# A change to a kernel

A Trainium2 kernel in raw Bass. Each change is traced through the code before it is run; then its result is given, and at the end why.

## The inputs

The reference program's inputs, by name, type and shape:

~~~text
L0_attn_hidden_states: float32 [8, 512, 128]
L0_attn_Wq: float32 [128, 128]
L0_attn_Wk: float32 [128, 128]
L0_attn_Wv: float32 [128, 128]
L0_attn_Wg: float32 [128, 128]
L0_attn_Wo: float32 [128, 128]
L0_attn_lepe_w: float32 [128, 1, 5]
L0_attn_lepe_b: float32 [128]
L0_ffn_shared_gate: float32 [256, 128]
L0_ffn_shared_up: float32 [256, 128]
L0_ffn_shared_down: float32 [128, 256]
L0_ffn_gate_w: float32 [8, 128, 256]
L0_ffn_up_w: float32 [8, 128, 256]
L0_ffn_down_w: float32 [8, 256, 128]
L0_ffn_router_w: float32 [8, 128]
L0_ffn_routing_bias: float32 [8]
~~~

## The kernel

This version passes the check below. Parts that the changes do not touch are left out, as marked.

~~~python
from contextlib import ExitStack
import numpy as np
import concourse.bass as bass
from concourse import mybir
P = 128
ALU = mybir.AluOpType
ACT = mybir.ActivationFunctionType
AX = mybir.AxisListType
F32 = mybir.dt.float32
F32R = mybir.dt.float32r
BF16 = mybir.dt.bfloat16
I32 = mybir.dt.int32
B, S, D = 8, 512, 128
T = S // P
NH, DK = 8, 16
E = 8
I = 256
HALVES = I // P
GU = 2 * I
EW = 2 * GU + I
TAPS = 5
PAD = TAPS // 2
VW = D + 2
EPS = 1e-5
LN_LINKS = 3
ROUTE_LINKS = 15
PLACE_LINKS = 6
NA = 5
GROUPS = (((1,0),(1,1),),((1,2),(1,3),(1,4),),((1,5),(1,6),(1,7),),((3,0),(3,1),),((3,2),(3,3),(3,4),),((3,5),(3,6),),((3,7),),)
NG = len(GROUPS)
XT, XB, HB, YB, GB, YG, ROOMS, POOL = 6, 5, 4, 3, 3, 3, 2, 4
PACE, HOP, NEAR = 160, 14, 10
HOP_PE, ADDRESS = 20, 11
LOADED, COLD = 4, 340
WARM = 20
LETTERS = "".join(chr(c) for c in range(35, 126) if c not in (39, 92))
URGENCY = (
# ... lines 38 to 55 left out
BLANK = 2 * T * D
def blocks(g):
    return 2 * T * len(GROUPS[g]) + E - 1
def pairs(g):
    return (blocks(g) + 1) // 2
def width(g, n):
    return min(2, blocks(g) - 2 * n)
def tiles(g):
    return T * len(GROUPS[g])
ROOM = max(blocks(g) for g in range(NG)) * P
LOADS = ([(("x", 0), 256, 1), (("squares",), 128, 1), (("router",), 4, 1), (("x", 1), 256, 1), (("tables",), 52, 1),
# ... lines 67 to 69 left out
def group_of(l, b):
    return next(g for g, members in enumerate(GROUPS) if (l, b) in members)
class Plan:
    def __init__(self):
        self.ops, self.line = {}, {}
        self.pair, self.first_pair = [], {}
        for g in range(NG):
            self.first_pair[g] = len(self.pair)
            self.pair += [(g, n) for n in range(pairs(g))]
        self.describe()
        self.search()
    UNORDERED = ("front", "silu", "hid", "sdown", "add", "out", "scatter", "gather")
    def op(self, key, engine, length, *needs, lands=0):
        needs = [n for n in needs if n]
        if engine and key[0] not in self.UNORDERED:
            line = key[:2] if len(key) > 2 and key[0] != "tap" else key[:1]
            if line in self.line:
                needs.append(self.line[line])
            self.line[line] = key
        self.ops[key] = (engine, length, needs, lands)
    def describe(self):
        op = self.op
        at, channel = 72, 0
        for key, kb, transfers in LOADS:
# ... lines 94 to 130 left out
            free += tuple(("scatter", g, n) for n in range(2 * tiles(g)))
# ... lines 132 to 139 left out
    def shared(self, l, b):
        op = self.op
        for half in range(HALVES):
            u = ("S", l, b, half)
            first = ("logits", l, b) if half == 0 else ("front", ("S", l, b, 0), 0)
            self.unit(u, ("lo", l, b), ("cut_shared_lo",), first)
            self.gated(u)
        op(("sdown", l, b), "PE", 182, ("hid", ("S", l, b, 1)))
        op(("add", l, b, "shared"), "DVE", 60, ("sdown", l, b))
    def unit(self, u, *needs, halves=2):
        if halves == 2:
            self.op(("front", u, 1), "PE", 73, *needs)
            needs = (("front", u, 1),)
        self.op(("front", u, 0), "PE", 73, *needs)
    def gated(self, u):
        self.op(("silu", u), "ACT", 50, ("front", u, 0))
        self.op(("hid", u), "DVE", 60, ("silu", u))
# ... lines 157 to 184 left out
    def experts(self, g):
        op = self.op
        done = [("store", self.first_pair[g] + n) for n in range(pairs(g))]
        for l, b in GROUPS[g]:
            for n in range(2 * T):
                op(("gather", l, b, n), "POOL", 126, *done, lands=200)
                done = [("gather", l, b, n)]
            op(("add", l, b, "first"), "DVE", 106, ("gather", l, b, 2 * T - 1), ("weigh", g))
            op(("add", l, b, "second"), "DVE", 106, ("add", l, b, "first"))
    def routed(self, r, g, n):
        op, u = self.op, ("R", r)
        def back(name, steps, *more):
            return (name, r - steps, *more) if r >= steps else None
        scattered = [("scatter", g, m) for m in range(2 * tiles(g))] if n == 0 else [("load", r - 1)]
# ... lines 199 to 214 left out
        def last(name):
            return (name, b - 1) if b else None
# ... lines 217 to 247 left out
    HELD = {"turn": "lo", "logits": "bias", "count": "based", "kv": "mask", "den": "invert", "spread": "rden_bc", "num": "attend", "project": "attended",
            "pair_turn": "pair_lo", "hidden_turn": "hT_copy", "down": "y_copy", "sdown": "add"}
    BETWEEN = ("pair_turn", "hidden_turn", "down", "regs", "pair_hi", "pair_lo", "silu", "hid", "hT_copy", "y_copy",
# ... lines 251 to 285 left out
    ROUTING = ("clamp", "sigmoid", "inverse", "probs", "best", "second", "choose", "count", "based", "place", "table",
               "weigh")
    def freed(self, n):
        u = self.units[n]
        if u[0] == "R":
            return ("hid", u), ("hid", u)
        if u[0] == "S":
            return ("hid", u), ("hid", u)
        b = u[1]
        return {"Q": (("q_cos", b), ("q_sin", b)), "VG": (("vT", b), ("og", b)), "KV": (("v_tok", b), ("v_tok", b))}[u[2]]
    def hop(self, key):
        return HOP_PE if self.ops[key][0] == "PE" else HOP
    def family(self, key):
        return (key[0], *key[1][0:3]) if key[0] in ("front", "silu", "hid") else key[0:3]
    def search(self):
        serial = {key: n for n, key in enumerate(self.ops)}
        families = list(dict.fromkeys(self.family(key) for key, o in self.ops.items() if o[0]))
        shift = {f: (LETTERS.index(c) - 44) / 10 for f, c in zip(families, URGENCY, strict=True)}
        self.schedule({key: (self.urgency(key) + shift[self.family(key)], self.stage(key), serial[key])
                       for key, o in self.ops.items() if o[0]})
    def schedule(self, rank):
# ... lines 307 to 321 left out
        for key, o in ops.items():
# ... lines 323 to 326 left out
        def finish(key):
            for user in users.get(key, ()):
                missing[user] -= 1
                if missing[user] == 0:
                    admit(user)
        def admit(key):
            engine, length, needs, lands = ops[key]
            t = 0
            for n in needs:
                o = ops[n]
                t = max(t, end[n] + (o[3] + self.hop(n) if o[0] != engine else 6))
            if engine is None:
                start[key], end[key] = 0, 0
                finish(key)
            else:
                ready_at[key] = t
                waiting.add(key)
        def after(key):
            return end[key] + ops[key][3] + self.hop(key) if key in end else None
# ... lines 346 to 384 left out
        def settle(key, t):
            name = key[0]
            if name == "front" and (key[2] == 1 or (*key[0:2], 1) not in ops):
                self.units.append(key[1])
                if key[1][0] in "RS":
                    self.hidden.append(key[1])
            if name in count:
                count[name] += 1
            if name == "sdown":
                self.shared_order.append(key[1:3])
            if name in self.HELD:
                i = min((i for i in range(POOL) if not bank[i] or after(bank[i]) is not None),
# ... lines 397 to 400 left out
            if name == "hi":
# ... lines 402 to 407 left out
                xt[i] = ("front", ("A", b, "VG") if l == 2 else ("S", l, b, 1), 0)
            if name == "gather" and key[3] == 0:
                i = min((i for i in range(YG) if not yg[i] or after(yg[i]) is not None),
                        key=lambda i: after(yg[i]) if yg[i] else 0)
# ... lines 412 to 414 left out
        for key in list(ops):
            if missing[key] == 0 and key not in end and key not in waiting:
                admit(key)
        while waiting:
            near = {}
            for key in waiting:
# ... lines 421 to 424 left out
                t = max(t, ready_at[key], free[engine])
                if key[0] in ("scatter", "gather"):
                    t = max(t, last_move + PACE)
                near.setdefault(engine, []).append((t, key))
            best = None
            for engine, candidates in near.items():
# ... lines 431 to 446 left out
            free[engine] = end[key]
            if key[0] in ("scatter", "gather"):
                last_move = t
            self.order[engine].append(key)
            finish(key)
        return True
    def through(self, key):
        t = self.start[key]
        return tuple(sum(1 for u in self.units if self.end.get(("front", u, j), t) + HOP <= t) for j in (1, 0))
def build(nc, x, wq, wqp, wk, wv, wg, wo, lepe_w, lepe_b, sgate, sup, sdown, gate_w, up_w, down_w,
          router, cos_f, sin_f, cos_t, sin_t, blockmask, headmask, tables, squares, out):
    plan = Plan()
# ... lines 459 to 463 left out
    with ExitStack() as ctx:
        def sb(name, shape, dt=F32):
            return ctx.enter_context(nc.sbuf_tensor(name, shape, dt))
        def ps(name, shape=(P, 512)):
            return ctx.enter_context(nc.psum_tensor(name, list(shape), F32))
        def sem(name):
            return ctx.enter_context(nc.semaphore(name))
# ... lines 471 to 480 left out
        QQ, KV, VG = slice(0, 2 * D), slice(2 * D, 4 * D), slice(3 * D, 5 * D)
# ... lines 482 to 486 left out
        NBMAX = ROOM // P
# ... lines 488 to 494 left out
        X = sb("X", [P, B, T, D])
        xn = sb("xn", [P, B, T, D])
        xt_hi = [sb(f"xt_hi{i}", [P, S], F32R) for i in range(XT)]
        xt_lo = [sb(f"xt_lo{i}", [P, S], F32R) for i in range(XT)]
# ... lines 499 to 501 left out
        minus_half = sb("minus_half", [P, T])
        groups = range(NG)
        wsel = [sb(f"wsel{g}", [P, 2, tiles(g)]) for g in groups]
        onehot = [sb(f"onehot{g}", [P, 2, tiles(g), E]) for g in groups]
        chosen = [sb(f"chosen{g}", [P, tiles(g) + 1, E], BF16) for g in groups]
        places = [sb(f"places{g}", [P, 2, tiles(g)], I32) for g in groups]
        offsets = [sb(f"offsets{g}", [P, blocks(g)], I32) for g in groups]
        TMAX = max(tiles(g) for g in groups)
        L_of = [sb(f"L{i}", [P, TMAX, E]) for i in range(2)]
        L = [L_of[g % 2][:, 0:tiles(g)] for g in groups]
# ... lines 512 to 537 left out
        sorted_rows = [nc.dram_tensor(f"x_sorted{i}", [ROOM, D], F32).ap() for i in range(ROOMS)]
        x_sorted = [sorted_rows[g % ROOMS][0:blocks(g) * P] for g in groups]
        y_sorted = [nc.dram_tensor(f"y_sorted{g}", [blocks(g) * P, D], F32).ap() for g in groups]
        x_loaded = [sem(f"x_loaded{b}") for b in range(B)]
# ... lines 542 to 550 left out
        earlier_done, half_set, ones_set, pads_set = sem("earlier_done"), sem("half_set"), sem("ones_set"), sem("pads_set")
        half_ready, gu_ready, silu_done, h_done = sem("half_ready"), sem("gu_ready"), sem("silu_done"), sem("h_done")
        xb_loaded = [sem(f"xb_loaded{i}") for i in range(XB)]
        y_stored = [sem(f"y_stored{i}") for i in range(YB)]
# ... lines 555 to 560 left out
        xn_done = {l: sem(f"xn_done{l}") for l in (1, 2, 3)}
        xnT_ready = {l: sem(f"xnT_ready{l}") for l in (1, 2, 3)}
        xt_hi_done = {l: sem(f"xt_hi_done{l}") for l in (1, 2, 3)}
        xt_lo_done = {l: sem(f"xt_lo_done{l}") for l in (1, 2, 3)}
        logits_ready = {l: sem(f"logits_ready{l}") for l in (1, 3)}
        bias_link = {l: sem(f"bias_link{l}") for l in (1, 3)}
        logits_read = {l: sem(f"logits_read{l}") for l in (1, 3)}
        clamped = sem("clamped")
        sig_done = sem("sig_done")
        route_link = sem("route_link")
        chosen_done = sem("chosen_done")
        weigh_link = sem("weigh_link")
        counts_ready = sem("counts_ready")
        counts_read = sem("counts_read")
        place_link = sem("place_link")
        pick_link = sem("pick_link")
        places_done = sem("places_done")
        offsets_done = sem("offsets_done")
        scattered = [sem(f"scattered{g}") for g in groups]
        gathered = [sem(f"gathered{b}") for b in range(B)]
        q_cos_done, q_sin_done, q_rot_done = sem("q_cos_done"), sem("q_sin_done"), sem("q_rot_done")
        k_copied, k_link, k_rot_done = sem("k_copied"), sem("k_link"), sem("k_rot_done")
        vT_done, v_tok_done, og_done = sem("vT_done"), sem("v_tok_done"), sem("og_done")
        kv_ready, kv_bd_done, den_ready, den_link = sem("kv_ready"), sem("kv_bd_done"), sem("den_ready"), sem("den_link")
        rden_done, widened, rbc_ready, rbc_done = (sem(n) for n in ("rden_done", "widened", "rbc_ready", "rbc_done"))
        conv0_done, conv_link, num_ready, att_done = sem("conv0_done"), sem("conv_link"), sem("num_ready"), sem("att_done")
        o_sum_done, oT_done, proj_ready = sem("o_sum_done"), sem("oT_done"), sem("proj_ready")
        stored = sem("stored")
        def wait(eng, s, value):
            if value > 0:
                eng.wait_ge(s, value)
        class Once:
            def __init__(self, eng):
                self.eng, self.reached = eng, {}
            def wait_ge(self, s, value):
                if value > self.reached.get(s, 0):
                    self.reached[s] = value
                    self.eng.wait_ge(s, value)
        def update(l, b, step):
            if step == "attention":
                return 4
            done = sorted(("first", "second", "shared"), key=lambda s: plan.start["add", l, b, s])
            return (0 if l == 1 else 4) + done.index(step) + 1
        def freed(n):
            u = units[n]
            if u[0] == "R":
                return (h_done, nth_hidden[u] + 1), (h_done, nth_hidden[u] + 1)
            if u[0] == "S":
                return (h_done, nth_hidden[u] + 1), (h_done, nth_hidden[u] + 1)
            b = u[1]
            return {"Q": ((q_cos_done, b + 1), (q_sin_done, b + 1)), "VG": ((vT_done, b + 1), (og_done, b + 1)),
                    "KV": ((v_tok_done, b + 1), (v_tok_done, b + 1))}[u[2]]
        def bank(u):
            return gu[nth_unit[u] % 2]
        def misc(*key):
            return pool_ps[plan.misc[key]]
        def run(engine, stages):
            for name, *key in plan.order[engine]:
                stages[name](*key)
        block = ctx.enter_context(nc.Block())
        aw_raw, router_raw = raw_attn[:, 0:NA * D], raw_attn[:, NA * D:]
        @block.sync
        def _(sp):
            once = Once(sp)
            def load_x(b):
                sp.dma_start(X[:, b], x[b].rearrange("(t p) d -> p t d", p=P)).then_inc(x_loaded[b], 16)
            def load(r):
                g, n = plan.pair[r]
                if n == 0:
                    once.wait_ge(scattered[g], 16 * 2 * tiles(g))
                wait(once, xbt_ready, r - XB + 1)
                k = width(g, n)
                sp.dma_start(xb[r % XB][:, 0:k], x_sorted[g][2 * n * P:(2 * n + k) * P].rearrange(
                    "(j p) d -> p j d", p=P)).then_inc(xb_loaded[r % XB], 16)
            def store(r):
                g, n = plan.pair[r]
                once.wait_ge(y_copied, r + 1)
                k = width(g, n)
                sp.dma_start(y_sorted[g][2 * n * P:(2 * n + k) * P].rearrange("(j p) d -> p j d", p=P),
                             ys[r % YB][:, 0:k]).then_inc(y_stored[r % YB], 16)
            def store_out(b):
                once.wait_ge(updated[b], 7)
                sp.dma_start(out[b].rearrange("(t p) d -> p t d", p=P), X[:, b]).then_inc(stored, 16)
            def blank(i):
                if i == 0:
                    once.wait_ge(zero_set, 1)
                zeros = yg[YG - 1][:].rearrange("p k t d -> p (k t d)")
                rows = sorted_rows[i].rearrange("(p n) d -> p (n d)", p=P)
                for at in range(0, ROOM, BLANK):
                    n = min(BLANK, ROOM - at)
                    sp.dma_start(rows[:, at:at + n], zeros[:, 0:n]).then_inc(blanked[i], 16)
# ... lines 652 to 684 left out
        def _(pe):
            once = Once(pe)
            held = {}
            def take(bank, done, value):
                if bank in held:
                    once.wait_ge(*held[bank])
                held[bank] = (done, value)
            def product3(dst, w_h, w_l, m_h, m_l, start, stop):
                pe.matmul(dst, w_h, m_h, start=start, stop=False)
                pe.matmul(dst, w_l, m_h, start=False, stop=False)
                return pe.matmul(dst, w_h, m_l, start=False, stop=stop)
            expert = {}
            def find_experts(r):
                g, n = plan.pair[r]
                if n == 0:
                    once.wait_ge(offsets_done, g + 1)
                end = min(n + LOADED, pairs(g))
                _, found = nc.values_load_multi_w_load_instructions(
                    offsets[g][0:1, 2 * n:min(2 * end, blocks(g))], engines=[mybir.EngineType.PE],
                    min_val=0, max_val=(E - 1) * EW, skip_runtime_bounds_check_because=(
                        "the first of the E bases is zero, so of E bases 1 to E lie at or under a block's first row"))
                for i in range(end - n):
                    expert[r + i] = found[2 * i:2 * i + 2]
            def pair_turn(r):
                once.wait_ge(xb_loaded[r % XB], 16 * (r // XB + 1))
                m = plan.misc["pair_turn", r]
                take(m, xbt_lo_done, r + 1)
                for j in range(width(*plan.pair[r])):
                    mm = pe.transpose(pool_ps[m][:, j * P:(j + 1) * P], xb[r % XB][:, j], ident)
                mm.then_inc(xbt_ready, 1)
            def front(u, j):
# ... lines 716 to 718 left out
                if u[0] == "R":
# ... lines 720 to 723 left out
                    at, v = slice(j * P, (j + 1) * P), expert[r][j]
                    hi = w_flat[:, bass.ds(v, GU)].bitcast(F32R)
                    lo = w_flat[:, bass.ds(v + GU, GU)].bitcast(F32R)
                    pe.matmul(dst[:, j], xbt_hi[r % 2][:, at], hi, start=True, stop=False)
                    pe.matmul(dst[:, j], xbt_lo[r % 2][:, at], hi, start=False, stop=False)
# ... lines 729 to 737 left out
                else:
# ... lines 739 to 748 left out
                    else:
                        base_col = (QQ if which == "Q" else VG).start
                        at = slice(base_col + j * D, base_col + (j + 1) * D)
                        mm = product3(dst[:, j], aw_hi[:, at], aw_lo[:, at], m_hi[:], m_lo[:], True, True)
                mm.then_inc(gu_ready if j == 0 else half_ready, 1)
            def hidden_turn(r):
                n = nth_hidden["R", r]
                once.wait_ge(h_done, n + 1)
                m = plan.misc["hidden_turn", r]
                take(m, hT_done, r + 1)
                for q in range(HALVES * width(*plan.pair[r])):
                    mm = pe.transpose(pool_ps[m][:, q * P:(q + 1) * P], hs[n % HB][:, q * P:(q + 1) * P], ident)
                mm.then_inc(hT_ready, 1)
            def down(r):
                once.wait_ge(hT_done, r + 1)
                m = plan.misc["down", r]
                take(m, y_copied, r + 1)
                dst = pool_ps[m]
                for j in range(width(*plan.pair[r])):
                    for half in range(HALVES):
                        at = (2 * j + half) * P
                        mm = pe.matmul(dst[:, j * D:(j + 1) * D], hT[r % 2][:, at:at + P],
                                       w_flat[:, bass.ds(expert[r][j] + 2 * GU + half * D, D)],
                                       start=half == 0, stop=half == 1)
                mm.then_inc(y_ready, 1)
            def shared_down(l, b):
                once.wait_ge(h_done, nth_hidden["S", l, b, 1] + 1)
                m = plan.misc["sdown", l, b]
                take(m, updated[b], update(l, b, "shared"))
                for t in range(T):
                    for half in range(HALVES):
                        n = nth_hidden["S", l, b, half]
                        mm = pe.matmul(pool_ps[m][:, t * D:(t + 1) * D], hs[n % HB][:, t * P:(t + 1) * P],
                                       swd[:, half * D:(half + 1) * D], start=half == 0, stop=half == 1)
                mm.then_inc(shared_ready, 1)
            def multiply_ones(m, n):
                for _ in range(n):
                    pe.matmul(pool_ps[m][:].rearrange("p (t n) -> p t n", t=T), ones_bf[:],
                              ones_bf[:].rearrange("p (o n) -> p o n", o=1).to_broadcast([P, T, P]), start=True, stop=True)
            def xn_turn(l, b):
                once.wait_ge(xn_done[l], b + 1)
                once.wait_ge(squares_loaded, 16)
                m = plan.misc["turn", l, b]
                take(m, xt_lo_done[l], b + 1)
                for t in range(T):
                    mm = pe.transpose(pool_ps[m][:, t * P:(t + 1) * P], xn[:, b, t], ident)
                mm.then_inc(xnT_ready[l], 1)
                if (l, b) == (1, 0):
                    multiply_ones((m + 1) % POOL, WARM // 2)
# ... lines 798 to 810 left out
            def count(g):
# ... lines 812 to 815 left out
                take(m, counts_read, g + 1)
                dst, n, c = pool_ps[m], tiles(g), chosen[g]
                pe.matmul(dst[:, 0:(n + 1) * E], earlier_bf[:], c[:].rearrange("p t e -> p (t e)"),
                          start=True, stop=False)
# ... lines 820 to 823 left out
            def kv(b):
                once.wait_ge(k_rot_done, b + 1)
                once.wait_ge(v_tok_done, b + 1)
                m = plan.misc["kv", b]
                take(m, kv_bd_done, b + 1)
                for t in range(T):
                    mm = pe.matmul(pool_ps[m][:, 0:VW], k_rot[:, t, :], v_tok[:, t, :], start=t == 0, stop=t == T - 1)
                mm.then_inc(kv_ready, 1)
            def denominators(b):
                once.wait_ge(kv_bd_done, b + 1)
                once.wait_ge(q_rot_done, b + 1)
                m = plan.misc["den", b]
                take(m, den_link, b + 1)
                for t in range(T):
                    mm = pe.matmul(pool_ps[m][:, t * NH:(t + 1) * NH], q_rot[:, t * P:(t + 1) * P], ks_bd[:],
                                   start=True, stop=True)
                mm.then_inc(den_ready, 1)
            def spread(b):
                once.wait_ge(widened, b + 1)
                m = plan.misc["spread", b]
                take(m, rbc_done, b + 1)
                wide = rden_wide[:].rearrange("p n d -> p (n d)")
                for t in range(T):
                    mm = pe.transpose(pool_ps[m][:, t * P:(t + 1) * P], wide[:, t * P:(t + 1) * P], ident)
                mm.then_inc(rbc_ready, 1)
            def numerators(b):
                once.wait_ge(kv_bd_done, b + 1)
                once.wait_ge(q_rot_done, b + 1)
                m = plan.misc["num", b]
                take(m, att_done, b + 1)
                pe.matmul(pool_ps[m][:], kv_bd[:], q_rot, start=True, stop=True).then_inc(num_ready, 1)
            def out_project(b):
                once.wait_ge(oT_done, b + 1)
                m = plan.misc["project", b]
                take(m, updated[b], 4)
                for t in range(T):
                    mm = pe.matmul(pool_ps[m][:, t * D:(t + 1) * D], oT[:, t * P:(t + 1) * P], wo_sb[:],
                                   start=True, stop=True)
                mm.then_inc(proj_ready, 1)
# ... lines 863 to 869 left out
        def _(act):
            once = Once(act)
            def copy(dst, src, ready, value, done, *free):
                once.wait_ge(ready, value)
                for s, n in free:
                    wait(once, s, n)
                nc.scalar.activation(dst, src, ACT.Copy).then_inc(done, 1)
            def y_copy(r):
                once.wait_ge(y_ready, r + 1)
                wait(once, y_stored[r % YB], 16 * (r // YB))
                n = width(*plan.pair[r]) * D
                nc.scalar.activation(ys[r % YB][:].rearrange("p j d -> p (j d)")[:, 0:n], misc("down", r)[:, 0:n],
                                     ACT.Copy).then_inc(y_copied, 1)
            def pair_hi(r):
                once.wait_ge(xbt_ready, r + 1)
                if r >= 2:
                    once.wait_ge(gu_ready, nth_unit["R", r - 2] + 1)
                n = width(*plan.pair[r]) * P
                nc.scalar.activation(xbt_hi[r % 2][:, 0:n], misc("pair_turn", r)[:, 0:n], ACT.Copy).then_inc(xbt_hi_done, 1)
            def silu(u):
                n = nth_hidden[u]
                once.wait_ge(gu_ready, nth_unit[u] + 1)
                wait(once, h_done, n - GB + 1)
                if u[0] == "R":
                    k = width(*plan.pair[u[1]])
                    src, dst = bank(u)[:, 0:k, 0:I], gs[n % GB][:].rearrange("p (j i) -> p j i", j=2)[:, 0:k]
                else:
                    src, dst = bank(u)[:, 0], gs[n % GB][:]
                nc.scalar.activation(dst, src, ACT.Silu).then_inc(silu_done, 1)
            def hT_copy(r):
                once.wait_ge(hT_ready, r + 1)
                wait(once, y_ready, r - 1)
                n = width(*plan.pair[r]) * I
                nc.scalar.activation(hT[r % 2][:, 0:n], misc("hidden_turn", r)[:, 0:n], ACT.Copy).then_inc(hT_done, 1)
            def round_xn(l, b):
                free = ()
                if plan.xt_before[l, b]:
                    free = ((gu_ready, nth_unit[plan.xt_before[l, b]] + 1),)
                copy(xt_hi[plan.xt_of[l, b]][:], misc("turn", l, b)[:], xnT_ready[l], b + 1, xt_hi_done[l], *free)
            def normalize(l, b, part):
                if part == 0:
                    once.wait_ge(shift_done[l], b + 1)
                    if l > 1:
                        once.wait_ge(xnT_ready[l - 1], b + 1)
                    if l == 2:
                        g = group_of(1, b)
                        once.wait_ge(scattered[g], 16 * 2 * tiles(g))
                for t in (2 * part, 2 * part + 1):
                    ins = nc.scalar.activation(xn[:, b, t], X[:, b, t], ACT.Identity, bias=shifts[:, l, b, t:t + 1],
                                               scale=rstd[:, l, b, t:t + 1])
                if part == 1:
                    ins.then_inc(xn_done[l], 1)
            def sigmoids(g):
                n = tiles(g)
                once.wait_ge(clamped, g + 1)
                nc.scalar.activation(pt[:, 0, 0:n], neg[:, 0:n], ACT.Silu)
                nc.scalar.activation(pt[:, 1, 0:n], pos[:, 0:n], ACT.Tanh, scale=0.5).then_inc(sig_done, 1)
            def keys(b):
                u = ("A", b, "KV")
                copy(k_tok, bank(u).rearrange("p j (t w d) -> p (j t) w d", t=2, w=2)[:, :, 0], gu_ready,
                     nth_unit[u] + 1, k_copied, (k_link, 2 * b), (w_lo_done, E))
            def values(b):
                u = ("A", b, "KV")
                copy(v_tok[:, :, 0:D], bank(u).rearrange("p j (t w d) -> p (j t) w d", t=2, w=2)[:, :, 1], gu_ready,
                     nth_unit[u] + 1, v_tok_done, (kv_ready, b), (pads_set, 1))
            def values_T(b):
                u = ("A", b, "VG")
                once.wait_ge(gu_ready, nth_unit[u] + 1)
                wait(once, conv_link, 4 * (b - 1))
                wait(once, att_done, b - 1)
                once.wait_ge(pads_set, 1)
                nc.scalar.activation(vT[b % 2][:, PAD:PAD + S], bank(u)[:, 0], ACT.Copy,
                                     accum_out=vsum[b % 2][:]).then_inc(vT_done, 1)
            def out_gate(b):
                u = ("A", b, "VG")
                copy(ogate[b % 2][:], bank(u)[:, 1], gu_ready, nth_unit[u] + 1, og_done, (oT_done, b - 1))
            def first_tap(b):
                once.wait_ge(vT_done, b + 1)
                wait(once, o_sum_done, b)
                if b == 0:
                    once.wait_ge(const_loaded, 144)
                nc.scalar.activation(conv, vT[b % 2][:, 0:S], ACT.Identity, bias=tap_bias[:, 0:1],
                                     scale=taps[:, 0:1]).then_inc(conv0_done, 1)
            def widen(b):
                copy(rden_wide[:], rden[:].rearrange("p (n o) -> p n o", o=1).to_broadcast([P, T * NH, DK]), rden_done,
                     b + 1, widened, (rbc_ready, b))
            def spread_rden(b):
                copy(rden_bc, misc("spread", b)[:], rbc_ready, b + 1, rbc_done, (att_done, b), (shared_lo_done, 1))
            def cut_weights(e):
                once.wait_ge(w_loaded[e // 2], 64)
                nc.scalar.activation(w[:, e, 0:GU].bitcast(F32R), raw[:, e], ACT.Copy).then_inc(w_hi_done, 1)
            def cut_router():
                once.wait_ge(router_loaded, 16)
                nc.scalar.activation(router_cut[:, 0], router_raw, ACT.Copy).then_inc(router_hi_done, 1)
            def cut_shared():
                once.wait_ge(shared_loaded, 48)
                nc.scalar.activation(sw_hi[:], raw[:, E], ACT.Copy).then_inc(shared_hi_done, 1)
            def cut_earlier():
                once.wait_ge(squares_loaded, 16)
                nc.scalar.activation(earlier_bf[:], earlier_raw, ACT.Copy).then_inc(earlier_done, 1)
            def cut_attn():
                once.wait_ge(attn_loaded, 80)
                nc.scalar.activation(aw_hi[:], aw_raw, ACT.Copy).then_inc(attn_hi_done, 1)
            run("ACT", {"cut_router": cut_router, "cut_shared": cut_shared, "cut_earlier": cut_earlier,
                        "cut_w": cut_weights, "cut_attn": cut_attn, "norm": normalize, "hi": round_xn,
                        "sigmoid": sigmoids, "pair_hi": pair_hi, "silu": silu, "hT_copy": hT_copy, "y_copy": y_copy,
                        "k_tok": keys, "v_tok": values, "vT": values_T, "og": out_gate, "conv0": first_tap,
                        "widen": widen, "rden_bc": spread_rden})
        @block.gpsimd
        def _(pool):
            once = Once(pool)
            def root(l, b):
                once.wait_ge(ln_link[l], (b + 1) * LN_LINKS)
                nc.gpsimd.tensor_tensor(rstd[:, l, b], ve[:, l, b], minus_half[:], ALU.pow).then_inc(rstd_done[l], 1)
            def pace(*key):
                half_through, through = plan.through(key)
                wait(once, half_ready, half_through)
                wait(once, gu_ready, through)
            def scatter(g, n):
                t, k = n // 2, n % 2
                l, b = GROUPS[g][t // T]
                once.wait_ge(xn_done[l], b + 1)
                once.wait_ge(places_done, g + 1)
                if n == 0 and g < ROOMS:
                    once.wait_ge(blanked[g], 16 * -(-ROOM // BLANK))
                if n == 0 and g >= ROOMS:
                    once.wait_ge(xbt_ready, first_pair[g - ROOMS] + pairs(g - ROOMS))
                pace("scatter", g, n)
                nc.gpsimd.indirect_dma_start(
                    x_sorted[g], bass.IndirectOffsetOnAxis(places[g][:, k, t:t + 1], 0),
                    xn[:, b, t % T], None).then_inc(scattered[g], 16)
            def gather(l, b, n):
                g = group_of(l, b)
                k, t = n // T, n % T
                slot = plan.yg_of[l, b]
                if n == 0:
                    last = first_pair[g] + pairs(g) - 1
                    for i in range(YB):
                        once.wait_ge(y_stored[i], 16 * ((last - i) // YB + 1))
                    old = plan.yg_before[l, b]
                    if old:
                        once.wait_ge(updated[old[1]], update(*old, "second"))
                    elif slot == YG - 1:
                        for i in range(ROOMS):
                            once.wait_ge(blanked[i], 16 * -(-ROOM // BLANK))
                at = GROUPS[g].index((l, b)) * T + t
                pace("gather", l, b, n)
                nc.gpsimd.indirect_dma_start(
                    yg[slot][:, k, t], None, y_sorted[g],
                    bass.IndirectOffsetOnAxis(places[g][:, k, at:at + 1], 0)).then_inc(gathered[b], 16)
            nc.gpsimd.memset(ones_bf[:], 1.0).then_inc(ones_set, 1)
            nc.gpsimd.memset(minus_half[:], -0.5).then_inc(half_set, 1)
            nc.gpsimd.memset(yg[YG - 1][:], 0.0).then_inc(zero_set, 1)
            nc.gpsimd.memset(vT[0][:], 0.0)
            nc.gpsimd.memset(vT[1][:], 0.0)
            nc.gpsimd.memset(v_tok[:], 1.0).then_inc(pads_set, 1)
            once.wait_ge(half_set, 1)
            run("POOL", {"root": root, "scatter": scatter, "gather": gather})
        @block.vector
        def _(dve):
            once = Once(dve)
            v = nc.vector
            def link(s, n):
                wait(once, s, n)
            def pair_lo(r):
                once.wait_ge(xbt_hi_done, r + 1)
                if r >= 2:
                    once.wait_ge(gu_ready, nth_unit["R", r - 2] + 1)
                n = width(*plan.pair[r]) * P
                v.tensor_tensor(xbt_lo[r % 2][:, 0:n], misc("pair_turn", r)[:, 0:n], xbt_hi[r % 2][:, 0:n].bitcast(F32),
                                ALU.subtract).then_inc(xbt_lo_done, 1)
# ... lines 1041 to 1049 left out
                if u[0] == "R":
                    k = width(*plan.pair[u[1]])
                    v.tensor_tensor(hs[n % HB][:].rearrange("p (j i) -> p j i", j=2)[:, 0:k],
                                    gs[n % GB][:].rearrange("p (j i) -> p j i", j=2)[:, 0:k], bank(u)[:, 0:k, I:GU],
                                    ALU.mult).then_inc(h_done, 1)
                else:
                    v.tensor_tensor(hs[n % HB][:], gs[n % GB][:], bank(u)[:, 1], ALU.mult).then_inc(h_done, 1)
            def flat(ap):
                return ap.rearrange("p t d -> p (t d)")
            def add(l, b, step):
                if step == "shared":
                    once.wait_ge(shared_ready, nth_shared[l, b] + 1)
                    wait(once, updated[b], update(l, b, "shared") - 1)
                    v.scalar_tensor_tensor(out=flat(X[:, b]), in0=misc("sdown", l, b)[:], scalar=0.5, in1=flat(X[:, b]),
                                           op0=ALU.mult, op1=ALU.add).then_inc(updated[b], 1)
                    return
                g, k = group_of(l, b), ("first", "second").index(step)
                if k == 0:
                    once.wait_ge(gathered[b], 16 * 2 * T * (1 if l == 1 else 2))
                    once.wait_ge(weigh_link, 3 * (g + 1))
                wait(once, updated[b], update(l, b, step) - 1)
                at = GROUPS[g].index((l, b)) * T
                for t in range(T):
                    ins = v.scalar_tensor_tensor(out=X[:, b, t], in0=yg[plan.yg_of[l, b]][:, k, t],
                                                 scalar=wsel[g][:, k, at + t:at + t + 1], in1=X[:, b, t],
                                                 op0=ALU.mult, op1=ALU.add)
                ins.then_inc(updated[b], 1)
            def bn_stats(l, b):
                if l == 1:
                    once.wait_ge(x_loaded[b], 16)
                else:
                    once.wait_ge(updated[b], 3 if l == 2 else 4)
                for t in range(T):
                    ins = v.bn_stats(stats[:, l, t], X[:, b, t, :])
                ins.then_inc(ln_link[l], 1)
            def moments(l, b):
                m = mv[:, l, b]
                once.wait_ge(ln_link[l], b * LN_LINKS + 1)
                for t in range(T):
                    ins = v.bn_aggr(m[:, t, :], stats[:, l, t])
                ins.then_inc(ln_link[l], 1)
                once.wait_ge(ln_link[l], b * LN_LINKS + 2)
                v.tensor_scalar(ve[:, l, b], m[:, :, 1], EPS, None, ALU.add).then_inc(ln_link[l], 1)
            def shift(l, b):
                once.wait_ge(rstd_done[l], b + 1)
                v.scalar_tensor_tensor(out=shifts[:, l, b], in0=mv[:, l, b, :, 0], scalar=-1.0, in1=rstd[:, l, b],
                                       op0=ALU.mult, op1=ALU.mult).then_inc(shift_done[l], 1)
            def cut_xn(l, b):
                once.wait_ge(xt_hi_done[l], b + 1)
                i = plan.xt_of[l, b]
                if plan.xt_before[l, b]:
                    once.wait_ge(gu_ready, nth_unit[plan.xt_before[l, b]] + 1)
                v.tensor_tensor(xt_lo[i][:], misc("turn", l, b)[:], xt_hi[i][:].bitcast(F32),
                                ALU.subtract).then_inc(xt_lo_done[l], 1)
            def biased(l, b):
                g = group_of(l, b)
                t0 = GROUPS[g].index((l, b)) * T
                halves = misc("logits", l, b)[:, 0:2 * T * E].rearrange("p (t r e) -> p t r e", t=T, r=2)
                rows = L[g][:, t0:t0 + T]
                once.wait_ge(logits_ready[l], b + 1)
                once.wait_ge(tables_loaded, 16)
                v.tensor_tensor(rows, halves[:, :, 0],
                                rbias_sb.rearrange("p (o e) -> p o e", o=1).to_broadcast([P, T, E]),
                                ALU.add).then_inc(bias_link[l], 1)
                once.wait_ge(bias_link[l], b + 1)
                v.tensor_tensor(rows, rows, halves[:, :, 1], ALU.add).then_inc(logits_read[l], 1)
            def each_tile(ap, n):
                return ap.rearrange("p (t o) -> p t o", o=1).to_broadcast([P, n, E])
            def each_expert(ap, n):
                return ap.rearrange("p (o e) -> p o e", o=1).to_broadcast([P, n, E])
            def clamp(g):
                n = tiles(g)
                for l, b in GROUPS[g]:
                    once.wait_ge(logits_read[l], b + 1)
                v.tensor_scalar(neg[:, 0:n], L[g], -1.0, None, ALU.min)
                v.tensor_scalar(pos[:, 0:n], L[g], -1.0, None, ALU.max).then_inc(clamped, 1)
            def inverse(g):
                n = tiles(g)
                once.wait_ge(clamped, g + 1)
                v.reciprocal(pt[:, 2, 0:n], neg[:, 0:n]).then_inc(route_link, 1)
            def probabilities(g):
                n, at, s = tiles(g), g * ROUTE_LINKS, route_link
                once.wait_ge(sig_done, g + 1)
                link(s, at + 1)
# ... lines 1134 to 1142 left out
            def best(g, k):
                n, at, s = tiles(g), g * ROUTE_LINKS + 4 + 6 * k, route_link
                src, rise = (pr, rest)[k][:, 0:n], each_expert(rising_sb, n)
                if k == 1:
# ... lines 1147 to 1159 left out
            def choose(g):
                n = tiles(g)
                once.wait_ge(route_link, (g + 1) * ROUTE_LINKS)
                v.memset(chosen[g][:, n], 0.0)
                v.tensor_tensor(chosen[g][:, 0:n], onehot[g][:, 0], onehot[g][:, 1],
                                ALU.add).then_inc(chosen_done, 1)
            def weigh(g):
                n, s = tiles(g), weigh_link
                once.wait_ge(route_link, g * ROUTE_LINKS + 11)
                v.tensor_tensor(psum2[:, 0:n], m_top[:, 0, 0:n], m_top[:, 1, 0:n], ALU.add).then_inc(s, 1)
                link(s, 3 * g + 1)
                v.reciprocal(psum2[:, 0:n], psum2[:, 0:n]).then_inc(s, 1)
                link(s, 3 * g + 2)
                v.scalar_tensor_tensor(out=wsel[g][:], in0=m_top[:, :, 0:n], scalar=0.5,
                                       in1=psum2[:, 0:n].rearrange("p (o t) -> p o t", o=1).to_broadcast([P, 2, n]),
                                       op0=ALU.mult, op1=ALU.mult).then_inc(s, 1)
            def based(g):
                n, at, s = tiles(g), g * PLACE_LINKS, place_link
                counts = misc("count", g)[:, 0:(n + 1) * E].rearrange("p (t e) -> p t e", e=E)
                once.wait_ge(counts_ready, g + 1)
# ... lines 1180 to 1190 left out
            def place(g):
                n, s = tiles(g), pick_link
                once.wait_ge(counts_read, g + 1)
                v.tensor_tensor(sel_f[:, :, 0:n], onehot[g][:],
                                place_f[:, 0:n].rearrange("p (o t) e -> p o t e", o=1).to_broadcast([P, 2, n, E]),
                                ALU.mult).then_inc(s, 1)
                link(s, 2 * g + 1)
                v.tensor_reduce(spot_f[:, :, 0:n], sel_f[:, :, 0:n], AX.X, ALU.add).then_inc(s, 1)
                link(s, 2 * g + 2)
                v.tensor_copy(places[g][:], spot_f[:, :, 0:n]).then_inc(places_done, 1)
            def table(g):
                nb, at, s = blocks(g), g * PLACE_LINKS, place_link
                link(s, at + 4)
                v.tensor_tensor(reached[:, 0:nb], each_tile(rows_sb[:, 0:nb], nb), each_expert(base[:], nb),
                                ALU.is_ge).then_inc(s, 1)
                link(s, at + 5)
                v.tensor_reduce(nexp[:, 0:nb], reached[:, 0:nb], AX.X, ALU.add).then_inc(s, 1)
                link(s, at + 6)
                v.tensor_scalar(offsets[g][:], nexp[:, 0:nb], -1.0, float(EW), ALU.add,
                                ALU.mult).then_inc(offsets_done, 1)
            def q_cos(b):
                u = ("A", b, "Q")
                once.wait_ge(gu_ready, nth_unit[u] + 1)
                wait(once, q_rot_done, b)
                if b == 0:
                    once.wait_ge(const_loaded, 144)
                    once.wait_ge(w_lo_done, E)
                v.tensor_tensor(qc, bank(u)[:, 0], cosf[:], ALU.mult).then_inc(q_cos_done, 1)
            def q_sin(b):
                u = ("A", b, "Q")
                once.wait_ge(gu_ready, nth_unit[u] + 1)
                wait(once, q_rot_done, b)
                if b == 0:
                    once.wait_ge(const_loaded, 144)
                    once.wait_ge(w_lo_done, E)
                v.tensor_tensor(qs, bank(u)[:, 1], sinf[:], ALU.mult).then_inc(q_sin_done, 1)
            def add_tap(b, j):
                if j == 1:
                    once.wait_ge(conv0_done, b + 1)
                else:
                    once.wait_ge(conv_link, (TAPS - 1) * b + j - 1)
                v.scalar_tensor_tensor(out=conv, in0=vT[b % 2][:, j:j + S], scalar=taps[:, j:j + 1], in1=conv,
                                       op0=ALU.mult, op1=ALU.add).then_inc(conv_link, 1)
            half = DK // 2
            def heads(ap, a, b):
                return ap.rearrange("p t (h d) -> p t h d", h=NH)[:, :, :, a:b]
            def angles(ap, a, b):
                return ap[:].rearrange("p t (o d) -> p t o d", o=1)[:, :, :, a:b].to_broadcast([P, T, NH, b - a])
            def rope_cos(b):
                once.wait_ge(k_copied, b + 1)
                wait(once, kv_ready, b)
                v.tensor_tensor(heads(k_rot[:], 0, DK), heads(k_tok, 0, DK), angles(cost, 0, DK), ALU.mult)
            def rope_sin(b):
                v.tensor_tensor(heads(ks_, 0, half), heads(k_tok, half, DK), angles(sint, 0, half),
                                        ALU.mult).then_inc(k_link, 1)
                v.tensor_tensor(heads(ks_, half, DK), heads(k_tok, 0, half), angles(sint, half, DK),
                                        ALU.mult).then_inc(k_link, 1)
            def rope_add(b):
                once.wait_ge(k_link, 2 * b + 2)
                v.tensor_tensor(k_rot[:], k_rot[:], ks_, ALU.add).then_inc(k_rot_done, 1)
            def add_q(b):
                once.wait_ge(q_cos_done, b + 1)
                once.wait_ge(q_sin_done, b + 1)
                wait(once, num_ready, b)
                v.tensor_tensor(q_rot, qc, qs, ALU.add).then_inc(q_rot_done, 1)
            def cut_weights(e):
                once.wait_ge(w_hi_done, e + 1)
                v.tensor_tensor(w[:, e, GU:2 * GU].bitcast(F32R), raw[:, e], w[:, e, 0:GU],
                                        ALU.subtract).then_inc(w_lo_done, 1)
            def mask_kv(b):
                src = misc("kv", b)
                once.wait_ge(kv_ready, b + 1)
                wait(once, num_ready, b)
                v.tensor_tensor(kv_bd[:], src[:, 0:D], bmask[:], ALU.mult)
                v.tensor_scalar(ks_bd[:], hmask[:], src[:, D:D + 1], None, ALU.mult).then_inc(kv_bd_done, 1)
            def invert(b):
                once.wait_ge(den_ready, b + 1)
                v.tensor_scalar(den[:], misc("den", b)[:, 0:T * NH], float(S), None, ALU.add).then_inc(den_link, 1)
                once.wait_ge(den_link, b + 1)
                wait(once, widened, b)
                v.reciprocal(rden[:], den[:]).then_inc(rden_done, 1)
            def attend(b):
                once.wait_ge(num_ready, b + 1)
                once.wait_ge(rbc_done, b + 1)
                once.wait_ge(vT_done, b + 1)
                wait(once, oT_done, b)
                v.scalar_tensor_tensor(out=att, in0=misc("num", b)[:], scalar=vsum[b % 2][:, 0:1], in1=rden_bc,
                                       op0=ALU.add, op1=ALU.mult).then_inc(att_done, 1)
            def apply_gate(b):
                once.wait_ge(att_done, b + 1)
                once.wait_ge(conv_link, 4 * b + 4)
                v.tensor_tensor(att, att, conv, ALU.add).then_inc(o_sum_done, 1)
                once.wait_ge(o_sum_done, b + 1)
                once.wait_ge(og_done, b + 1)
                wait(once, proj_ready, b)
                v.tensor_tensor(oT, att, ogate[b % 2][:], ALU.mult).then_inc(oT_done, 1)
            def add_attention(b):
                once.wait_ge(proj_ready, b + 1)
                once.wait_ge(updated[b], 3)
                v.tensor_tensor(flat(X[:, b]), misc("project", b)[:], flat(X[:, b]), ALU.add).then_inc(updated[b], 1)
            def cut_router():
                once.wait_ge(router_hi_done, 1)
                v.tensor_tensor(router_cut[:, 1], router_raw, router_cut[:, 0].bitcast(F32),
                                ALU.subtract).then_inc(router_lo_done, 1)
            def cut_shared():
                once.wait_ge(shared_hi_done, 1)
                v.tensor_tensor(sw_lo[:], raw[:, E], sw_hi[:].bitcast(F32), ALU.subtract).then_inc(shared_lo_done, 1)
            def cut_attn():
                once.wait_ge(attn_hi_done, 1)
                v.tensor_tensor(aw_lo[:], aw_raw, aw_hi[:].bitcast(F32), ALU.subtract).then_inc(attn_lo_done, 1)
# ... lines 1301 to 1309 left out
def shape_constants():
# ... lines 1311 to 1318 left out
    return {
        "cos_f": np.ascontiguousarray(np.tile(cos, (1, NH)).T), "sin_f": np.ascontiguousarray(np.tile(sin, (1, NH)).T),
# ... lines 1321 to 1328 left out
def kernel(**inputs):
# ... lines 1330 to 1346 left out
    for name, array in arrays.items():
        named[f"{name}_dram"] = np.ascontiguousarray(array)
        args[name] = nc.dram_tensor(f"{name}_dram", array.shape, F32, kind="ExternalInput").ap()
    args["out"] = nc.dram_tensor("out_dram", [B, S, D], F32, kind="ExternalOutput").ap()
# ... lines 1351 to 1354 left out
~~~

## The check

Each version is built for the chip and then run in the instruction-level simulator with its race detector on. The run must end, and the outputs must be finite and agree with the reference within bounds. A version can fail by a data race, a semaphore race, a deadlock, NaN or inf, wrong values, a read of memory that it has not written, or a refusal by the build. The simulator fills memory that was never written with NaN and refuses most reads of bytes that still belong to an earlier tile. The race detector takes semaphore waits and drains, with what follows from them, as order. Queue order serves between TensorE's matmuls and transposes, except in the row-tile case below; on another engine it does not order a compute instruction's write after an earlier compute instruction's read, whatever the distance. It also counts as data races, when nothing orders them, two engines on one PSUM bank and 32-partition quadrant, reads included; two matmuls from different row tiles of one tiling mode into one bank and quadrant; and two Pool instructions in which different Q7 cores both read or both write the same 16 partitions, the cores being counted from each operand's start partition. A wait on an engine's compute instruction covers its earlier compute instructions. Most reads of SBUF or PSUM bytes last written under another tensor's name are refused, padding included.

## Change 1, to the kernel above

~~~diff
--- before.py
+++ after.py
@@ -576,8 +576,8 @@
         pick_link = sem("pick_link")
         places_done = sem("places_done")
         offsets_done = sem("offsets_done")
-        scattered = [sem(f"scattered{g}") for g in groups]
-        gathered = [sem(f"gathered{b}") for b in range(B)]
+        scattered = [[sem(f"scattered{g}_{i}") for i in range(2)] for g in groups]
+        gathered = [[sem(f"gathered{b}_{i}") for i in range(2)] for b in range(B)]
         q_cos_done, q_sin_done, q_rot_done = sem("q_cos_done"), sem("q_sin_done"), sem("q_rot_done")
         k_copied, k_link, k_rot_done = sem("k_copied"), sem("k_link"), sem("k_rot_done")
         vT_done, v_tok_done, og_done = sem("vT_done"), sem("v_tok_done"), sem("og_done")
@@ -627,7 +627,8 @@
             def load(r):
                 g, n = plan.pair[r]
                 if n == 0:
-                    once.wait_ge(scattered[g], 16 * 2 * tiles(g))
+                    for i in range(2):
+                        once.wait_ge(scattered[g][i], 16 * tiles(g))
                 wait(once, xbt_ready, r - XB + 1)
                 k = width(g, n)
                 sp.dma_start(xb[r % XB][:, 0:k], x_sorted[g][2 * n * P:(2 * n + k) * P].rearrange(
@@ -913,7 +914,8 @@
                         once.wait_ge(xnT_ready[l - 1], b + 1)
                     if l == 2:
                         g = group_of(1, b)
-                        once.wait_ge(scattered[g], 16 * 2 * tiles(g))
+                        for i in range(2):
+                            once.wait_ge(scattered[g][i], 16 * tiles(g))
                 for t in (2 * part, 2 * part + 1):
                     ins = nc.scalar.activation(xn[:, b, t], X[:, b, t], ACT.Identity, bias=shifts[:, l, b, t:t + 1],
                                                scale=rstd[:, l, b, t:t + 1])
@@ -981,10 +983,11 @@
             def root(l, b):
                 once.wait_ge(ln_link[l], (b + 1) * LN_LINKS)
                 nc.gpsimd.tensor_tensor(rstd[:, l, b], ve[:, l, b], minus_half[:], ALU.pow).then_inc(rstd_done[l], 1)
-            def pace(*key):
-                half_through, through = plan.through(key)
-                wait(once, half_ready, half_through)
-                wait(once, gu_ready, through)
+            under_way = []
+            def two_under_way(landed, value):
+                if len(under_way) == 2:
+                    once.wait_ge(*under_way.pop(0))
+                under_way.append((landed, value))
             def scatter(g, n):
                 t, k = n // 2, n % 2
                 l, b = GROUPS[g][t // T]
@@ -994,10 +997,10 @@
                     once.wait_ge(blanked[g], 16 * -(-ROOM // BLANK))
                 if n == 0 and g >= ROOMS:
                     once.wait_ge(xbt_ready, first_pair[g - ROOMS] + pairs(g - ROOMS))
-                pace("scatter", g, n)
+                two_under_way(scattered[g][n % 2], 16 * (n // 2 + 1))
                 nc.gpsimd.indirect_dma_start(
                     x_sorted[g], bass.IndirectOffsetOnAxis(places[g][:, k, t:t + 1], 0),
-                    xn[:, b, t % T], None).then_inc(scattered[g], 16)
+                    xn[:, b, t % T], None).then_inc(scattered[g][n % 2], 16)
             def gather(l, b, n):
                 g = group_of(l, b)
                 k, t = n // T, n % T
@@ -1013,10 +1016,10 @@
                         for i in range(ROOMS):
                             once.wait_ge(blanked[i], 16 * -(-ROOM // BLANK))
                 at = GROUPS[g].index((l, b)) * T + t
-                pace("gather", l, b, n)
+                two_under_way(gathered[b][n % 2], 16 * (n // 2 + 1 + (0 if l == 1 else T)))
                 nc.gpsimd.indirect_dma_start(
                     yg[slot][:, k, t], None, y_sorted[g],
-                    bass.IndirectOffsetOnAxis(places[g][:, k, at:at + 1], 0)).then_inc(gathered[b], 16)
+                    bass.IndirectOffsetOnAxis(places[g][:, k, at:at + 1], 0)).then_inc(gathered[b][n % 2], 16)
             nc.gpsimd.memset(ones_bf[:], 1.0).then_inc(ones_set, 1)
             nc.gpsimd.memset(minus_half[:], -0.5).then_inc(half_set, 1)
             nc.gpsimd.memset(yg[YG - 1][:], 0.0).then_inc(zero_set, 1)
@@ -1065,7 +1068,8 @@
                     return
                 g, k = group_of(l, b), ("first", "second").index(step)
                 if k == 0:
-                    once.wait_ge(gathered[b], 16 * 2 * T * (1 if l == 1 else 2))
+                    for i in range(2):
+                        once.wait_ge(gathered[b][i], 16 * T * (1 if l == 1 else 2))
                     once.wait_ge(weigh_link, 3 * (g + 1))
                 wait(once, updated[b], update(l, b, step) - 1)
                 at = GROUPS[g].index((l, b)) * T
~~~

### Trace

Step 1. Hunks in order.
- `scattered` and `gathered` become pairs of semaphores: 7 to 14 and 8 to 16 names.
- SP `load` waits on both halves of `scattered[g]`, each at `16 * tiles(g)`.
- ACT `normalize` for l == 2 waits on the same two values.
- `pace` (waits on `half_ready`, `gu_ready`) is removed. `two_under_way` holds a list of at most two (semaphore, value) entries on Pool.
- `scatter` calls it and increments `scattered[g][n % 2]`.
- `gather` calls it and increments `gathered[b][n % 2]`, with an offset of T for l = 3.
- DVE `add` waits on both halves of `gathered[b]`.
- No tensor, shape or bank changes.

Step 2. Totals of `scattered`. Group 0 has two members, so tiles = 8 and there are 16 scatters, n = 0..15. Even n are 8 DMAs, giving 128; odd n also give 128. The wait is `16 * tiles(g)` = 128 for each. Group 1 has three members, tiles = 12, 24 scatters, 192 on each half, wait 192. Group 6 has one member, tiles = 4, 8 scatters, 64 and 64, wait 64. Every total is exact, so neither SP nor ACT can pass early or wait for an increment that never comes.

Step 3. Totals of `gathered`. Each (l, b) has 2T = 8 gathers, four per parity, 64 per half. For l = 1 DVE waits 64. After l = 3 each half holds 128, and DVE waits 16*4*2 = 128. Only l = 1 and l = 3 occur in `GROUPS`, so `(0 if l == 1 else T)` covers both.

Step 4. The list, run by hand for group 0. n = 0: list empty, append (S0, 16). n = 1: one entry, append (S1, 16). n = 2: two entries, wait S0 >= 16, append (S0, 32), issue. n = 3: wait S1 >= 16, append (S1, 32). n = 8: pops n = 6's (S0, 64), appends (S0, 80). n = 15: pops n = 13's (S1, 112), appends (S1, 128). The next move, whatever its group, pops (S0, 128) of n = 14. At most two DMAs are in flight, on different semaphores within one group.

Step 5. Can a wait be met by other increments? The Trainium skill's DMA page warns that two in-flight DMAs sharing one semaphore can fill each other's count. DMA n + 2 on S0 is issued only after n's full count has been waited for, since n + 1 lies between them and the popped entry is then n or later. When another group's move or a gather falls between, n is popped even earlier. `Once` skips only values already reached. The same holds for gathers: n = 6 of l = 1 leaves value 64, popped within two moves; l = 3, n = 0 appends 16*(0+1+4) = 80. Each intermediate wait has exactly its required increments issued.

Step 6. Does this hold if the plan issues n out of order? `scatter` and `gather` are in `UNORDERED`. Gathers are chained by `done = [("gather", l, b, n)]`. The scatter needs are in left-out lines of `describe` and nearby. The printed `if n == 0` waits on `blanked` and `xbt_ready` already need n = 0 first. The rank ends in `serial[key]`, which favours n order for equal urgency. An inversion such as 2 before 0 would upset the values, but no printed line shows one. This remains a small open risk.

Step 7. Semaphores of one parity across l = 1 and l = 3: might DVE's wait for 64 see l = 3 increments? Gathers of l = 3 follow stores of their group, which follow scatters waiting `xn_done[3]`, which depends on X updates after the l = 1 adds. The earlier wait on DVE is therefore ordered before those increments.

Step 8. Waits lost with `pace`: `half_ready` and `gu_ready`. Which accesses might have leaned on them?
- Scatter reads `xn[:, b]`: `once.wait_ge(xn_done[l], b + 1)` remains.
- Scatter reads `places[g]`: `places_done` at g + 1 remains, and `places` is one tensor per group.
- Scatter writes `x_sorted[g]`: for g < 2, `blanked[g]` is waited for; for g >= 2, `xbt_ready` reaches the end of group g - 2. A turn waits for `xb_loaded`, so those loads have finished reading DRAM.
- Gather reads `y_sorted[g]`: the loop over `YB` waits for every store up to `last`. With last = r, slot i has (r - i)//3 + 1 stores, the value used.
- Gather writes `yg[slot]`: `updated[...]` at the old "second" step remains. The first use of slot 2 waits for all `blanked`, which follow `zero_set` and cover the reads of zeros.
Each access keeps its direct wait; the removed ones gave pacing only.

Step 9. Overwrite of `xn` at l = 2 by ACT: all scatters of `group_of(1, b)` must have read it. Both halves are waited for in part 0, and part 1 follows on ACT. The PE reader is covered by `xnT_ready[l - 1]`. l = 3 overwrites l = 2, which no scatter reads. `load` needs both halves because it may read any row of `x_sorted[g]`, and it waits for both before the first pair; later pairs follow on SP.

Step 10. Overlap of moves. Two scatters in flight write the same DRAM tensor at distinct rows, given by places of distinct (token, choice). Before the change nothing waited for a scatter's completion between scatters, so overlap now is a subset of what could occur there. Two gathers write distinct `[:, k, t]` slices.

Step 11. Deadlock? The new waits name only DMAs already issued on Pool, with no condition left after issue. Their completion needs no later instruction. `root` may be delayed behind such a wait but not for ever. Removing waits on PE progress cannot form a cycle.

Step 12. Build limits. The skill gives 256 semaphores per core. Printed names plus those used in printed code for the left-out declarations come to about 139 before and 154 after. The full total cannot be formed, but the margin is wide. `nc.gpsimd` instructions keep their operands; `under_way` is a Python list filled at build time. Every user of the old names in printed lines is converted; `plan.through` is merely unused.

Step 13. Weighing. No certain fault appears. The riskiest new item is the reuse of one parity semaphore by successive DMAs, closed by `once.wait_ge(*under_way.pop(0))` before every move from the third on. What remains is the unseen scatter order. The forecast is that the version passes.

Verdict before the run: it passes the check (chance of passing: 88 in 100).

### Result

The version passed the check. It also gave the right result on a Trainium2 chip.

## Why change 1 passed

A near version failed with a semaphore race:

~~~text
SemaphoreRace: Pool (I-9252) waits for semaphore $199 scattered0 >= 16, which can be met by Pool (I-9246) (incremented it to 16) and also by Pool (I-9249) (incremented it to 32): on hardware the wait may pass after either.
~~~

From that version to this one (the hunks that bear on the fault; 3 others are left out):

~~~diff
--- before.py
+++ after.py
@@ -577,6 +577,6 @@
         places_done = sem("places_done")
         offsets_done = sem("offsets_done")
-        scattered = [sem(f"scattered{g}") for g in groups]
-        gathered = [sem(f"gathered{b}") for b in range(B)]
+        scattered = [[sem(f"scattered{g}_{i}") for i in range(2)] for g in groups]
+        gathered = [[sem(f"gathered{b}_{i}") for i in range(2)] for b in range(B)]
         q_cos_done, q_sin_done, q_rot_done = sem("q_cos_done"), sem("q_sin_done"), sem("q_rot_done")
         k_copied, k_link, k_rot_done = sem("k_copied"), sem("k_link"), sem("k_rot_done")
@@ -996,8 +998,8 @@
                 if n == 0 and g >= ROOMS:
                     once.wait_ge(xbt_ready, first_pair[g - ROOMS] + pairs(g - ROOMS))
-                two_under_way(scattered[g], 16 * (n + 1))
+                two_under_way(scattered[g][n % 2], 16 * (n // 2 + 1))
                 nc.gpsimd.indirect_dma_start(
                     x_sorted[g], bass.IndirectOffsetOnAxis(places[g][:, k, t:t + 1], 0),
-                    xn[:, b, t % T], None).then_inc(scattered[g], 16)
+                    xn[:, b, t % T], None).then_inc(scattered[g][n % 2], 16)
             def gather(l, b, n):
                 g = group_of(l, b)
@@ -1015,8 +1017,8 @@
                             once.wait_ge(blanked[i], 16 * -(-ROOM // BLANK))
                 at = GROUPS[g].index((l, b)) * T + t
-                two_under_way(gathered[b], 16 * (n + 1 + (0 if l == 1 else 2 * T)))
+                two_under_way(gathered[b][n % 2], 16 * (n // 2 + 1 + (0 if l == 1 else T)))
                 nc.gpsimd.indirect_dma_start(
                     yg[slot][:, k, t], None, y_sorted[g],
-                    bass.IndirectOffsetOnAxis(places[g][:, k, at:at + 1], 0)).then_inc(gathered[b], 16)
+                    bass.IndirectOffsetOnAxis(places[g][:, k, at:at + 1], 0)).then_inc(gathered[b][n % 2], 16)
             nc.gpsimd.memset(ones_bf[:], 1.0).then_inc(ones_set, 1)
             nc.gpsimd.memset(minus_half[:], -0.5).then_inc(half_set, 1)
~~~

The riskiest place is the wait that `two_under_way` makes before every move from the third on, while a newer DMA may still be in flight. In the near version all DMAs of group 0 incremented `scattered0`. The wait for 16 before n = 2 could then be met by I-9246 or by I-9249, likely n = 0 and n = 1. The message states the rule: one wait must not be reachable through different increments that nothing orders. The Trainium skill's DMA page gives the chip's reason: a DMA posts its 16 in pieces from engines that finish independently, so two in-flight DMAs on one semaphore can fill each other's count.

Here `scattered[g][n % 2]` with `16 * (n // 2 + 1)` keeps neighbours apart: n = 0 raises one semaphore to 16 and n = 1 raises the other. DMA n + 2, which shares n's semaphore, is issued only after `once.wait_ge(*under_way.pop(0))` has seen n's full count. So 16 has one source. The gathers follow the same pattern with `gathered[b][n % 2]`, and their l = 3 values start at 80 after l = 1 has ended at 64. The near version's message names only the scatter; its gather form would likely meet the same report (not run).

The trace in hindsight. The forecast was right, and steps 4 and 5 decided it.

Step 10 is false in "nothing waited for a scatter's completion between scatters". For g >= `ROOMS` the `xbt_ready` wait before n = 0 implies loads that had waited for all of `scattered[g - ROOMS]`, and the removed pace waits could imply more. "Subset" is therefore unproved; the distinct rows carry that step, and they rest on partly unprinted code.

Step 12's 139 and 154 can be recounted from the printed declarations and uses, but "the margin is wide" is unsupported. By that count 99 semaphores come before `scattered0`, which the message numbers $199. If the numbers are handed out in order, the 154 end near $253, close to the limit of 256.

Step 6 rested on left-out scheduling lines. The pass settles for this plan that no issue order upset a wait, and that the build has enough semaphores. The chip gave the right result.

To carry over. When a queue of in-flight DMAs gains waits on individual completions, check that every increment a wait does not count is ordered after that wait or after the increments it counts: DMAs in flight together without such an order need separate semaphores, and awaiting a semaphore's previous full count before reusing it gives that order.
